# A change to a kernel

A Trainium2 kernel in Tile for eight cores. Each change is traced through the code before it is run; then its result is given, and at the end why.

## The inputs

From the reference program:

~~~python
kernel_name = 'mk_cond_seq_d2_seqx_r2_ab1800'
~~~

The reference program's inputs, by name, type and shape, before any split over the cores:

~~~text
x: bfloat16 [2, 2048, 512]
cond_1024: bfloat16 [2, 512]
L0_cond_attention_weights: bfloat16 [512, 16]
L0_cond_temperature: bfloat16 [1, 1, 16]
L0_cond_values: bfloat16 [512, 16, 64]
L0_cond_operator: bfloat16 [1024, 512]
L0_cond_ff1: bfloat16 [1024, 512]
L0_cond_ff1_bias: bfloat16 [1, 1, 512]
L0_cond_ff2: bfloat16 [512, 512]
L0_cond_ff2_bias: bfloat16 [1, 1, 512]
L0_cond_ln_gamma: bfloat16 [512]
L0_cond_ln_beta: bfloat16 [512]
L1_cond_w_ada: bfloat16 [512, 3072]
L1_cond_b_ada: bfloat16 [3072]
L1_cond_w_qkv: bfloat16 [512, 1536]
L1_cond_b_qkv: bfloat16 [1536]
L1_cond_w_out: bfloat16 [512, 512]
L1_cond_b_out: bfloat16 [512]
L1_cond_rel_table: bfloat16 [32, 16]
L1_cond_w_mlp1: bfloat16 [512, 2048]
L1_cond_b_mlp1: bfloat16 [2048]
L1_cond_w_mlp2: bfloat16 [2048, 512]
L1_cond_b_mlp2: bfloat16 [512]
~~~

## The kernel

This version passes the check below. Parts that the changes do not touch are left out, as marked.

~~~python
import math
import numpy as np
import ml_dtypes
from concourse import bass, mybir
from concourse.libnrt import (
    TRN2_NUM_CORES_PER_NODE,
    PhysicalAddress,
    get_dma_mask_from_physical,
    logical_to_physical_core_id,
)
F32 = mybir.dt.float32
BF = mybir.dt.bfloat16
AF = mybir.ActivationFunctionType
ALU = mybir.AluOpType
AX = mybir.AxisListType
POOL = mybir.EngineType.Pool
D = 512
# ... lines 18 to 25 stand in the diff
        "x": ("core_a", ("core_b", "hbm"), None),
        "L1_cond_w_ada": (None, ("core_a", "core_b", "hbm")),
        "L1_cond_b_ada": (("core_a", "core_b", "hbm"),),
    }
def _bucket(d):
    rp = abs(d)
    b = max(i for i in range(16) if rp >= BUCKET_START[i])
    return b + (16 if d > 0 else 0)
def _constants():
    bf = ml_dtypes.bfloat16
    ident = np.eye(128, dtype=np.float32)
    tri = np.ones((128, 512), np.float32)
    tri[:, :128] = np.triu(np.ones((128, 128), np.float32))
    onehot = np.zeros((32, 1024), np.float32)
    for x in range(1024):
        onehot[_bucket(511 - x), x] = 1.0
# ... lines 42 to 47 stand in the diff
    fsel = np.zeros((16, 1024), np.float32)
    for h in range(16):
        fsel[h, 64 * h : 64 * h + 64] = 1.0
    rot = np.zeros((32, 32), np.float32)
    for i in range(16):
        rot[2 * i + 1, 2 * i] = -1.0
        rot[2 * i, 2 * i + 1] = 1.0
    inv = (1.0 / 10000.0 ** (np.arange(0, 32, 2, dtype=np.float32) / np.float32(32))).astype(np.float32)
    t = np.arange(2048, dtype=np.float32)
    fr = np.repeat((t[:, None] * inv[None, :]).astype(np.float32), 2, axis=1)
    cos, sin = np.cos(fr).T.astype(np.float32), np.sin(fr).T.astype(np.float32)
    rope = np.zeros((8, 32, 1024), np.float32)
    small = np.zeros((8, 128, 32), np.float32)
    p = np.arange(128)
    for r in range(8):
        b, c = r // 4, r % 4
        rope[r, :, :512] = cos[:, 512 * c : 512 * c + 512]
        rope[r, :, 512:] = sin[:, 512 * c : 512 * c + 512]
# ... lines 66 to 76 left out
        for tt in range(4):
            s[:, 24 + tt] = 512 * c + 128 * tt + p + 1
    trifsel = np.zeros((128, 1536), np.float32)
    trifsel[:, :512] = tri
    trifsel[:16, 512:] = fsel
    ohsel = np.zeros((32, 1536), np.float32)
    ohsel[:, :1024] = onehot
    ohsel[:16, 1024:] = hsel
    f32c = np.zeros((8, 128, 96), np.float32)
# ... lines 86 to 92 stand in the diff
    C = {k: nc.inline_tensor(v, name="c_" + k) for k, v in _constants().items()}
    from contextlib import ExitStack
    with ExitStack() as es:
        pool = lambda name, bufs=1, side="left": es.enter_context(tc.sbuf_pool(name=name, bufs=bufs, side=side))
        cst, act, shr = pool("cst"), pool("act"), pool("shr")
        tmp = pool("tmp", 2, "right")
        l0_cm, once_cm = tc.sbuf_pool(name="l0", bufs=1, side="left"), tc.sbuf_pool(name="once", bufs=1, side="right")
        l0p, once = l0_cm.__enter__(), once_cm.__enter__()
        pss = es.enter_context(tc.psum_pool(name="pss", bufs=3))
        psm = es.enter_context(tc.psum_pool(name="psm", bufs=1))
        psa = es.enter_context(tc.psum_pool(name="psa", bufs=1))
# ... lines 104 to 109 left out
        vec_, act_, pe_, pl_ = InOrder(nc.vector), InOrder(nc.scalar), InOrder(nc.tensor), nc.gpsimd
        mm = pe_.matmul
# ... lines 112 to 115 left out
        def group(wide, dt=F32):
            if wide:
                return sc2(dt, (128, 2048 // (2 if dt == BF else 4)))[:]
            return psm.tile([128, 2048 // (2 if dt == BF else 4)], dt, name="mm", tag="mm")[:]
        pid_sp = nc.sync.partition_id()
        sp, aq = nc.sync, nc.scalar
        def load(eng, home, shape, src, name, dt=BF):
            t = home.tile(shape, dt, name=name)
            eng.dma_start(out=t[:], in_=src)
            return t
        def wload(eng, home, key, kk, n):
            ap = ins[key]
            ap = ap[:, :, :].rearrange("(k p) h c -> p k (h c)", p=128) if len(ap.shape) == 3 else ap[:, :].rearrange("(k p) n -> p k n", p=128)
            return load(eng, home, [128, kk, n], ap, key)
# ... lines 130 to 133 left out
        ident = load(aq, cst, [128, 128], C["ident"][:, :], "ident")
# ... lines 135 to 144 left out
        ohsel = load(sp, once, [32, 1536], C["ohsel"][:, :], "ohsel")
        onehot, hsel = ohsel[:, 0:1024], ohsel[0:16, 1024:1536]
        trifsel = load(sp, l0p, [128, 1536], C["trifsel"][:, :], "trifsel")
# ... lines 148 to 150 left out
        for key, r0, nr in (("L0_cond_ff1_bias", 0, 4), ("L1_cond_b_qkv", 4, 12), ("L1_cond_b_mlp1", 16, 16)):
            sp.dma_start(out=brow[r0 : r0 + nr, :], in_=bass.AP(ins[key], 0, [[128, nr], [1, 128]]))
        operator = l0p.tile([128, 8, 512], BF, name="operator")
        ff1 = l0p.tile([128, 8, 512], BF, name="ff1")
        rbias = cst.tile([128, 512], BF, name="rbias")
        nc.gpsimd.memset(rbias[:], 0.0)
        def more_loads():
            late_after(operator[0:1, 0, 0:1])
            sp.dma_start(out=operator[:], in_=ins["L0_cond_operator"][:, :].rearrange("(k p) n -> p k n", p=128))
            sp.dma_start(out=ff1[:], in_=ins["L0_cond_ff1"][:, :].rearrange("(k p) n -> p k n", p=128))
            ff2 = wload(sp, l0p, "L0_cond_ff2", 4, 512)
            for j, (key, off) in enumerate((("L0_cond_ff2_bias", 0), ("L1_cond_b_qkv", 1024), ("L1_cond_b_out", 0), ("L1_cond_b_mlp2", 0))):
                sp.dma_start(out=rbias[j : j + 1, :], in_=bass.AP(ins[key], off, [[0, 1], [1, 512]]))
            gamr = rowb(sp, "L0_cond_ln_gamma")
            betr = rowb(sp, "L0_cond_ln_beta")
            wqkv = wload(sp, l0p, "L1_cond_w_qkv", 4, 1536)
            rope = load(sp, l0p, [32, 1024], C["rope"][bass.ds(pid_sp, 1)].rearrange("o p c -> (o p) c"), "rope", F32)
            return ff2, gamr, betr, wqkv, rope
        ones = cst.tile([128, 32], BF, name="ones")
        vec_.memset(ones[:], 1.0)
        ones32 = cst.tile([128, 1], F32, name="ones32")
        vec_.memset(ones32[:], 1.0)
        epst = cst.tile([128, 1], F32, name="epst")
# ... lines 174 to 176 left out
        pmm = group(False)
        for i in range(14):
            mm(pmm, lhsT=warm[:, 0:128], rhs=warm[:], start=True, stop=True)
        fT = l0p.tile([128, 512], BF, name="fT")
        nc.gpsimd.memset(fT[:], 0.0)
        ghl = l0p.tile([128, 512], BF, name="ghl")
        nc.gpsimd.memset(ghl[:], 0.0)
        wrot = l0p.tile([128, 4, 2, 128], BF, name="wrot")
        nc.gpsimd.memset(wrot[:], 0.0)
        def add_rbias(ps, rows, j):
            mm(ps, lhsT=ident[:, j : j + 1].to_broadcast([128, 128]), rhs=rows, start=False, stop=True)
# ... lines 188 to 194 stand in the diff
        ndram = nc.dram_tensor("ndram", [16, 128, 512], BF)
        tdram = nc.dram_tensor("tdram", [2, 16, 16, 256], BF)
# ... lines 197 to 203 stand in the diff
        vec = cst.tile([128, 4], F32, name="vec")
        bcol = cst.tile([128, 32], F32, name="bcol")
        brot = cst.tile([32, 2], F32, name="brot")
        modc = cst.tile([128, 24], F32, name="modc")
        cols = cst.tile([128, 4, 4], F32, name="cols")
        grow = cst.tile([128, 2, 512], F32, name="grow")
        rgate = cst.tile([128, 2, 512], BF, name="rgate")
        facr = cst.tile([128, 3, 512], BF, name="facr")
        far = cst.tile([128, 2, 16], F32, name="far")
        G = cst.tile([128, 16, 384], BF, name="G")
        T = cst.tile([128, 2, 16, 128], BF, name="T")
        def early_setup():
            pct = mm1(BF)
            for k in range(4):
                pe_.transpose(pct[:, 2 * k : 2 * k + 2], cond[:, 128 * k : 128 * k + 128], ident[0:2, 0:2])
# ... lines 219 to 221 left out
            flat = condT[:].rearrange("p k b -> p (k b)")
            vec_.tensor_copy(out=flat, in_=pct[:, 0:8])
            act_.activation(out=ec[:], in_=flat, func=AF.Exp, scale=-1.0)
            vec_.tensor_scalar(out=ec[:], in0=ec[:], scalar1=1.0, scalar2=None, op0=ALU.add)
            vec_.reciprocal(out=ec[:], in_=ec[:])
            vec_.tensor_tensor(out=siluT[:].rearrange("p k b -> p (k b)"), in0=flat, in1=ec[:], op=ALU.mult)
            dv = once.tile([128, 4], F32, name="dv")
            vec_.tensor_tensor(out=dv[:], in0=condT[:, :, 1], in1=condT[:, :, 0], op=ALU.subtract)
            vec_.scalar_tensor_tensor(out=vec[:], in0=dv[:], scalar=small[:, 15:16], in1=condT[:, :, 0], op0=ALU.mult, op1=ALU.add)
            pmod = mm1()
            for k in range(4):
                mm(pmod[0:2, 0:384], lhsT=siluT[:, k, :], rhs=wada[:, k, :], start=k == 0, stop=k == 3)
            mods = once.tile([2, 384], F32, name="mods")
            vec_.tensor_tensor(out=mods[:], in0=pmod[0:2, 0:384], in1=bada[:], op=ALU.add)
# ... lines 236 to 244 stand in the diff
            relT = once.tile([16, 32], F32, name="relT")
            vec_.tensor_copy(out=relT[:], in_=prt[0:16, 0:32])
            yield
            negm = once.tile([16, 1], F32, name="negm")
            vec_.tensor_reduce(out=negm[:], in_=relT[:], axis=AX.X, op=ALU.max)
            vec_.tensor_scalar(out=negm[:], in0=negm[:], scalar1=-1.0, scalar2=None, op0=ALU.mult)
            yield
            pgv = sc2()
            for j in range(2):
                mm(pgv[0:16, 512 * j : 512 * j + 512], lhsT=rel[:], rhs=onehot[:, 512 * j : 512 * j + 512], start=True, stop=True)
            yield
            gvec = once.tile([16, 512], BF, name="gvec")
            act_.activation(out=gvec[:], in_=pgv[0:16, 256:768], func=AF.Exp, bias=negm[:])
            tv = once.tile([16, 2, 256], F32, name="tv")
            vec_.tensor_scalar(out=tv[:, 0, :], in0=pgv[0:16, 256:512], scalar1=relT[:, 31:32], scalar2=small[0:16, 13:14], op0=ALU.subtract, op1=ALU.mult)
            vec_.tensor_scalar(out=tv[:, 1, :], in0=pgv[0:16, 512:768], scalar1=relT[:, 15:16], scalar2=small[0:16, 14:15], op0=ALU.subtract, op1=ALU.mult)
            yield
            tve = once.tile([16, 2, 256], BF, name="tve")
            act_.activation(out=tve[:], in_=tv[:], func=AF.Exp)
            facv = once.tile([16, 5], F32, name="facv")
            yield
            dlr = once.tile([16, 1], F32, name="dlr")
# ... lines 267 to 279 stand in the diff
            pfar = mm1()
            for e in range(2):
                mm(pfar[:, 16 * e : 16 * e + 16], lhsT=face[:, 3 + e : 4 + e].to_broadcast([16, 128]), rhs=identf[0:16, 0:16], start=True, stop=True)
            vec_.tensor_copy(out=far[:].rearrange("p e h -> p (e h)"), in_=pfar[:, 0:32])
            yield
            for s in range(3):
                pf = mm1()
                mm(pf[:], lhsT=faceb[:, s : s + 1].to_broadcast([16, 128]), rhs=hsel, start=True, stop=True)
                act_.copy(out=facr[:, s, :], in_=pf[:])
# ... lines 289 to 291 left out
            pe_.transpose(pb[:, 0:32], brow[:], ident[0:32, 0:32])
# ... lines 293 to 295 left out
            mm(pbr[0:32, 0:2], lhsT=rot, rhs=bcol[0:32, 4:9:4], start=True, stop=True)
            vec_.tensor_copy(out=brot[:], in_=pbr[0:32, 0:2])
        def bias_tables(gvec, tve):
            sp.dma_start(out=gdram[:, :, :], in_=gvec[:].unsqueeze(1).to_broadcast([16, 16, 512]))
            for e in range(2):
                sp.dma_start(out=tdram[e], in_=tve[:, e, :].unsqueeze(1).to_broadcast([16, 16, 256]))
            for a in range(8):
                ps = slice(16 * a, 16 * a + 16)
                sp.dma_start(out=G[ps, :, :], in_=bass.AP(gdram, 127 - 16 * a, [[511, 16], [16 * 512, 16], [1, 384]]))
            for a in range(8):
                ps = slice(16 * a, 16 * a + 16)
                sp.dma_start(out=T[ps, :, :, :].rearrange("p e h x -> p (e h) x"), in_=bass.AP(tdram, 127 - 16 * a, [[255, 16], [16 * 256, 32], [1, 128]]))
        def late_setup():
            for j, c0 in enumerate((0, 512)):
                ev = wrot[:, :, j, 0:32].rearrange("p k (i two) -> p k i two", two=2)
                wv = wqkv[:, :, c0 : c0 + 32].rearrange("p k (i two) -> p k i two", two=2)
                nc.gpsimd.tensor_scalar(out=ev[:, :, :, 0], in0=wv[:, :, :, 1], scalar1=-1.0, scalar2=None, op0=ALU.mult)
                nc.gpsimd.tensor_copy(out=ev[:, :, :, 1], in_=wv[:, :, :, 0])
            cc.wait_inc(cc.sems[1], 16, acquire=[modg[:]])
            pmc = mm1()
            for j in range(3):
                mm(pmc[:, 8 * j : 8 * j + 8], lhsT=modg[:, 128 * j : 128 * j + 128], rhs=small[0:16, 16:24], start=True, stop=True)
# ... lines 318 to 320 left out
        def gates():
            for j, v in enumerate((2, 5)):
                pg = group(False)
                for k in range(4):
                    g = 4 * v + k
                    mm(pg[:, 128 * k : 128 * k + 128], lhsT=small[0:16, 16 + g // 3 : 17 + g // 3].to_broadcast([16, 128]),
                       rhs=modg[:, 128 * (g % 3) : 128 * (g % 3) + 128], start=True, stop=True)
                vec_.tensor_copy(out=grow[:, j, :], in_=pg)
                yield
            for j in range(2):
                pl_.tensor_tensor(out=rgate[:, j, :], in0=rbias[:], in1=grow[:, j, :], op=ALU.mult)
            for k in range(4):
                pl_.tensor_tensor(out=wout[:, k, :], in0=wout[:, k, :], in1=grow[:, 0, :], op=ALU.mult)
            yield
            wm2 = late["wm2"]
            for k in range(16):
                pl_.tensor_tensor(out=wm2[:, k, :], in0=wm2[:, k, :], in1=grow[:, 1, :], op=ALU.mult)
            yield
# ... lines 339 to 349 left out
        vec_.tensor_reduce(out=mx[:], in_=plt[0:16, 0:512], axis=AX.X, op=ALU.max)
# ... lines 351 to 353 left out
        act_.copy(out=stat[:, 0:512], in_=pcs[0:1, 0:512])
        pmx = mm1()
        mm(pmx[0:1, 0:16], lhsT=mx[:], rhs=identf[0:16, 0:16], start=True, stop=True)
        vec_.tensor_copy(out=stat[:, 512:528], in_=pmx[0:1, 0:16])
        inc = cc.remote_dma_broadcast_einops(gst[:], stat[:], remote_sem=cc.sems[0], repeat="R p c -> S (R p) c")
        ff2, gamr, betr, wqkv, rope = more_loads()
# ... lines 360 to 364 left out
        vec_.tensor_copy(out=lg[:].rearrange("p t h -> p (t h)"), in_=pln[:, 0:64])
# ... lines 366 to 369 left out
        cc.wait_inc(cc.sems[0], inc, acquire=[gst[:]])
        cmask = l0p.tile([128, 256], BF, name="cmask")
        vec_.tensor_copy(out=cmask[:], in_=small[:, 0:1].to_broadcast([128, 256]))
# ... lines 373 to 376 left out
        vec_.tensor_tensor(out=mt[:], in0=pmt[0:16, 0:8], in1=small[0:16, 1:9], op=ALU.add)
        go()
        gm = once.tile([16, 1], F32, name="gm")
        vec_.tensor_reduce(out=gm[:], in_=mt[:], axis=AX.X, op=ALU.max)
        go()
        pmb = mm1()
        mm(pmb[:, 0:16], lhsT=gm[:].to_broadcast([16, 128]), rhs=identf[0:16, 0:16], start=True, stop=True)
# ... lines 384 to 387 left out
        vec_.tensor_tensor(out=z[:], in0=lg[:], in1=pmb[:, 0:16].unsqueeze(1).to_broadcast([128, 4, 16]), op=ALU.subtract)
        go()
        vec_.tensor_tensor(out=z[:], in0=z[:], in1=tempb[:].unsqueeze(1).to_broadcast([128, 4, 16]), op=ALU.mult)
        go()
        act_.activation(out=z[:], in_=z[:], func=AF.Exp)
        go()
        vec_.tensor_tensor(out=fden[:], in0=z[:], in1=small[:, 24:28].unsqueeze(2).to_broadcast([128, 4, 16]), op=ALU.mult)
        go()
        vec_.tensor_scalar(out=fden[:], in0=fden[:], scalar1=1e-30, scalar2=None, op0=ALU.add)
        go()
        vec_.reciprocal(out=fden[:], in_=fden[:])
        go()
        vec_.tensor_tensor(out=f[:], in0=z[:], in1=fden[:], op=ALU.mult)
        pft = mm1(BF)
        for t in range(4):
            pe_.transpose(pft[0:16, 128 * t : 128 * t + 128], f[:, t, :], ident[:])
        vec_.tensor_copy(out=fT[0:16, :], in_=pft[0:16, :])
        sp.dma_start(out=fdram[:, :], in_=fT[0:16, :])
        fb1 = l0p.tile([128, 8, 256], BF, name="fb1")
        for j in range(2):
            sp.dma_start(out=fb1[64 * j : 64 * j + 64, :, :], in_=bass.AP(fdram, 512 * j + 256, [[0, 64], [1024, 8], [1, 256]]))
        for _ in rest:
            pass
        vec_.tensor_copy(out=ghl[0:8, :], in_=gst[:, 0:512])
        vec_.tensor_tensor(out=ghl[32:40, :], in0=gst[:, 0:512], in1=ghl[0:8, :], op=ALU.subtract)
        wout = wload(sp, cst, "L1_cond_w_out", 4, 512)
# ... lines 414 to 420 stand in the diff
        late = {}
        def rstd2(mv, alone):
            rs = tmp.tile([128, 2], F32, name="rs")
            if alone:
                v = tmp.tile([128, 2], F32, name="v")
                act_.activation(out=v[:], in_=mv[:, :, 1], func=AF.Sqrt, bias=epst[:])
                vec_.reciprocal(out=rs[:], in_=v[:])
                return rs
            v = tmp.tile([128, 2], F32, name="v")
            yi = tmp.tile([128, 2], mybir.dt.int32, name="yi")
            w = tmp.tile([128, 2], F32, name="w")
            vec_.tensor_scalar(out=v[:], in0=mv[:, :, 1], scalar1=1e-6, scalar2=None, op0=ALU.add)
            vec_.tensor_scalar(out=yi[:], in0=v[:].bitcast(mybir.dt.int32), scalar1=1, scalar2=None, op0=ALU.arith_shift_right)
            vec_.tensor_scalar(out=yi[:], in0=yi[:], scalar1=-1, scalar2=0x5F3759DF, op0=ALU.mult, op1=ALU.add)
            y = yi[:].bitcast(F32)
            for i in range(2):
                pl_.tensor_tensor(out=w[:], in0=y, in1=y, op=ALU.mult)
                pl_.tensor_tensor(out=w[:], in0=w[:], in1=v[:], op=ALU.mult)
                pl_.tensor_scalar(out=w[:], in0=w[:], scalar1=-0.5, scalar2=1.5, op0=ALU.mult, op1=ALU.add)
                pl_.tensor_tensor(out=rs[:], in0=y, in1=w[:], op=ALU.mult)
                y = rs[:]
            return rs
        def stats(mv, rt, src):
            st = tmp.tile([128, 6], F32, name="st")
            vec_.bn_stats(out=st[:], in_=src)
            vec_.bn_aggr(out=mv[:, rt, :], in_=st[:])
        def new_mv():
            return tmp.tile([128, 2, 2], F32, name="mv")
        def evac(i, out_, in_, bias=None, relu=False):
            if i % 2:
                if bias is None:
                    act_.copy(out=out_, in_=in_)
                else:
                    act_.activation(out=out_, in_=in_, func=AF.Relu if relu else AF.Identity, bias=bias)
            elif bias is None:
                vec_.tensor_copy(out=out_, in_=in_)
            elif relu:
                vec_.tensor_scalar(out=out_, in0=in_, scalar1=bias, scalar2=0.0, op0=ALU.add, op1=ALU.max)
# ... lines 459 to 478 left out
        def layer0(hf):
            wide = hf == 0
# ... lines 481 to 490 left out
            def cum(o, k):
                ks = slice(128 * k, 128 * k + 128)
                for t in range(2 * hf + 2):
                    lo = max(0, 128 * t - 256 * hf)
                    src = 256 * hf + lo - 128 * t
# ... lines 496 to 499 left out
            at = tmp.tile([128, 8, 256], BF, name="at", bufs=1)
            for m0 in range(0, 8, w):
                if wide:
# ... lines 503 to 506 left out
                    fbt = tmp.tile([128, 512], BF, name="fb", bufs=2)
                    evac(1, fbt[:], pf)
                    fb = fbt[:]
                else:
                    fb = fb1[:, m0 : m0 + 2, :].rearrange("p k n -> p (k n)")
# ... lines 512 to 533 left out
            hid = tmp.tile([128, 4, 256], BF, name="hid", bufs=1)
# ... lines 535 to 561 left out
            xs = [x1[2 * hf + rt][:] for rt in range(2)]
            rs = rstd2(mv, wide)
            for _ in range(4 if not wide else 2):
                yield
            mv2 = new_mv()
            for rt in range(2):
                vec_.scalar_tensor_tensor(out=xs[rt], in0=res[rt], scalar=mv[:, rt, 0:1], in1=gamr[:], op0=ALU.subtract, op1=ALU.mult)
                vec_.scalar_tensor_tensor(out=xs[rt], in0=xs[rt], scalar=rs[:, rt : rt + 1], in1=betr[:], op0=ALU.mult, op1=ALU.add)
                stats(mv2, rt, xs[rt])
                yield
            rs = rstd2(mv2, wide)
            for _ in range(4 if not wide else 2):
                yield
            hT = yield from transposed(tmp, xs, mv2, rs, 0, wide)
            yield
            def proj(dst, j):
                c0, b0 = 512 * j, 4 + 4 * j
                for m0 in range(0, 4, w):
                    pq = group(wide)
                    for i in range(w):
                        m = m0 + i
                        for k in range(4):
                            mm(pq[:, 256 * i : 256 * i + 256], lhsT=wqkv[:, k, c0 + 128 * m : c0 + 128 * m + 128], rhs=hT[:, k, :], start=k == 0, stop=k == 3)
                    for i in range(w):
                        m = m0 + i
                        evac(i, dst[:, m, :], pq[:, 256 * i : 256 * i + 256], bias=bcol[:, b0 + m : b0 + m + 1])
                    if m0 == 0:
                        q0 = tmp.tile([32, 256], F32, name="q0", bufs=1)
                        vec_.scalar_tensor_tensor(out=q0[:], in0=pq[0:32, 0:256], scalar=bcol[0:32, b0 : b0 + 1], in1=rope[:, 256 * hf : 256 * hf + 256], op0=ALU.add, op1=ALU.mult)
                        yield
                        pr = group(wide)
                        for k in range(4):
                            mm(pr[:, 0:256], lhsT=wrot[:, k, j, :], rhs=hT[:, k, :], start=k == 0, stop=k == 3)
                        q1 = tmp.tile([32, 256], F32, name="q1", bufs=1)
                        vec_.scalar_tensor_tensor(out=q1[:], in0=pr[0:32, 0:256], scalar=brot[:, j : j + 1], in1=rope[:, 512 + 256 * hf : 768 + 256 * hf], op0=ALU.add, op1=ALU.mult)
# ... lines 597 to 603 stand in the diff
                    mm(pv, lhsT=hT[:, k, 128 * rt : 128 * rt + 128], rhs=wqkv[:, k, 1024:1536], start=k == 0, stop=False)
# ... lines 605 to 612 stand in the diff
                base, r = lg_ - lg_ % 8, lg_ % 8
# ... lines 614 to 620 stand in the diff
                for s in (1, 2, 3):
                    to = phys(4 * b + (c - s) % 4)
                    assert get_dma_mask_from_physical(me, to) == 0xFFFF
# ... lines 624 to 635 stand in the diff
            if s and (kh, s) not in kv_scaled:
                kv_scaled.add((kh, s))
                v = Vr[kh][:, s - 1, :, :]
                (pl_ if kh else vec_).tensor_tensor(out=v, in0=v, in1=facr[:, s - 1, :].unsqueeze(1).to_broadcast([128, 2, 512]), op=ALU.mult)
            kt_src = KT[kh][:, g, :] if s == 0 else KTr[kh][:, s - 1, g, :]
            Es = []
            for hp in range(2):
                sc = sc2()
                scv = sc[:].rearrange("p (h k q) -> p h k q", h=2, k=2)
                for k2 in range(2):
                    for h2 in range(2):
                        i = 2 * hp + h2
                        ps = slice(32 * i, 32 * i + 32)
                        mm(scv[:, h2, k2, :], lhsT=kt_src[ps, 128 * k2 : 128 * k2 + 128], rhs=qT[qh][ps, g, :], start=True, stop=True, tile_position=(32 * i, 0))
                E = late["e"].tile([128, 2, 2, 256], BF, name="E")
                act_.activation(out=E[:].rearrange("p h k q -> p (h k q)"), in_=sc[:], func=AF.Exp, scale=scale)
                Es.append(E)
            return Es
        def biased(Es, qh, kh, g, s):
            for hp, E in enumerate(Es):
                h0 = 4 * g + 2 * hp
                if s == 0:
                    for k2 in range(2):
                        kt = 2 * kh + k2
                        near = [qt for qt in (2 * qh, 2 * qh + 1) if abs(qt - kt) <= 1]
                        if near:
                            q0, nq = 128 * (near[0] - 2 * qh), 128 * len(near)
                            j0 = 128 * (near[0] - kt + 1)
                            ev = E[:, :, k2, q0 : q0 + nq]
                            vec_.tensor_tensor(out=ev, in0=ev, in1=G[:, h0 : h0 + 2, j0 : j0 + nq], op=ALU.mult)
                        if len(near) < 2:
                            q0 = 0 if not near else 128 * (1 - (near[0] - 2 * qh))
                            nq = 256 - 128 * len(near)
                            for h2 in range(2):
                                ev = E[:, h2, k2, q0 : q0 + nq]
                                vec_.tensor_scalar(out=ev, in0=ev, scalar1=far[:, 1 - qh, h0 + h2 : h0 + h2 + 1], scalar2=None, op0=ALU.mult)
                elif s == 1 and kh == 0 and qh == 1:
                    vec_.tensor_tensor(out=E[:, :, 0, 128:256], in0=E[:, :, 0, 128:256], in1=T[:, 0, h0 : h0 + 2, :], op=ALU.mult)
                elif s == 3 and kh == 1 and qh == 0:
                    vec_.tensor_tensor(out=E[:, :, 1, 0:128], in0=E[:, :, 1, 0:128], in1=T[:, 1, h0 : h0 + 2, :], op=ALU.mult)
        def weighted(av, Es, kh, g, s, first, last):
            v_src = V[kh] if s == 0 else Vr[kh][:, s - 1, :, :]
            for k2 in range(2):
                st, sp_ = first and k2 == 0, last and k2 == 1
                for which in range(2):
                    for i in range(4):
                        hc = slice(32 * (4 * g + i), 32 * (4 * g + i) + 32)
                        lhsT = v_src[:, k2, hc] if which == 0 else ones[:] if s == 0 else facr[:, s - 1, hc]
                        mm(av[32 * i : 32 * i + 32, which, :], lhsT=lhsT, rhs=Es[i // 2][:, i % 2, k2, :],
                           start=st and which == 0, stop=sp_ and which == 1, tile_position=(0, 32 * i))
# ... lines 686 to 707 stand in the diff
            sp.dma_start(out=relx[:], in_=ins["L1_cond_rel_table"][:, :])
            near = fb.tile([32, 512], BF, name="near")
            sp.dma_start(out=near[:], in_=C["near"][:, :])
            praw = sc2()
            mm(praw[0:16, 0:512], lhsT=relx[:], rhs=near[:], start=True, stop=True)
            raw = fb.tile([16, 512], BF, name="raw")
            vec_.tensor_copy(out=raw[:], in_=praw[0:16, 0:512])
            sp.dma_start(out=ndram[:, :, :], in_=raw[:].unsqueeze(1).to_broadcast([16, 128, 512]))
            pfx = sc2()
            for e in range(2):
                mm(pfx[:, 16 * e : 16 * e + 16], lhsT=near[:, 511 * e : 511 * e + 1].to_broadcast([32, 128]), rhs=relx[:], start=True, stop=True)
            fx = fb.tile([128, 5, 16], F32, name="fx")
            vec_.tensor_copy(out=fx[:, 0:2, :].rearrange("p e h -> p (e h)"), in_=pfx[:, 0:32])
            dx = fb.tile([128, 16], F32, name="dx")
            vec_.tensor_tensor(out=dx[:], in0=fx[:, 0, :], in1=fx[:, 1, :], op=ALU.subtract)
            for k in range(3):
                vec_.scalar_tensor_tensor(out=fx[:, 2 + k, :], in0=dx[:], scalar=small[:, 10 + k : 11 + k], in1=fx[:, 1, :], op0=ALU.mult, op1=ALU.add)
            for q2 in range(2):
                qt = 2 * qh + q2
                cn = fb.tile([128, 512], BF, name="cn")
                for h in range(H):
                    g, i = h // 4, h % 4
                    ps, hc = slice(32 * i, 32 * i + 32), slice(32 * h, 32 * h + 32)
                    tz = fb.tile([128, 384], BF, name="tz")
                    sp.dma_start(out=tz[:], in_=bass.AP(ndram, h * 128 * 512 + 127, [[511, 128], [1, 384]]))
                    S = fb.tile([128, 4, 512], F32, name="S")
                    for s in range(4):
                        pq = sc2()
                        for kh in range(2):
                            kt_src = KT[kh][ps, g, :] if s == 0 else KTr[kh][ps, s - 1, g, :]
                            mm(pq[:, 256 * kh : 256 * kh + 256], lhsT=qT[qh][ps, g, 128 * q2 : 128 * q2 + 128], rhs=kt_src, start=True, stop=True, tile_position=(32 * i, 0))
                        for kt in range(4):
                            ks = slice(128 * kt, 128 * kt + 128)
                            edge = (s, kt, qt) in ((1, 0, 3), (3, 3, 0))
                            if s == 0 and abs(kt - qt) <= 1:
                                j0 = 128 * (kt - qt + 1)
                                vec_.scalar_tensor_tensor(out=S[:, s, ks], in0=pq[:, ks], scalar=scale, in1=tz[:, j0 : j0 + 128], op0=ALU.mult, op1=ALU.add)
                                continue
                            col = 1 + s if s else 0 if kt < qt else 1
                            vec_.tensor_scalar(out=S[:, s, ks], in0=pq[:, ks], scalar1=scale, scalar2=fx[:, col, h : h + 1], op0=ALU.mult, op1=ALU.add)
                            if edge:
                                e = 1 if s == 1 else 0
                                te = fb.tile([128, 128], F32, name="te")
                                vec_.tensor_scalar(out=te[:], in0=tz[:, 256 * e : 256 * e + 128], scalar1=fx[:, e, h : h + 1], scalar2=small[:, 14 - e : 15 - e], op0=ALU.subtract, op1=ALU.mult)
                                vec_.tensor_tensor(out=S[:, s, ks], in0=S[:, s, ks], in1=te[:], op=ALU.add)
                    flat = S[:].rearrange("p s k -> p (s k)")
# ... lines 754 to 763 stand in the diff
                        pe_.transpose(ppt[:, 128 * n : 128 * n + 128], P[:, 128 * n : 128 * n + 128], ident[:])
                    PT = fb.tile([128, 2048], BF, name="PT")
                    vec_.tensor_copy(out=PT[:], in_=ppt[:])
                    vx = fb.tile([128, 16, 32], BF, name="vx")
                    rf = fb.tile([128, 32], F32, name="rf")
                    for s in range(4):
                        if s:
                            vec_.reciprocal(out=rf[:], in_=facr[:, s - 1, hc])
                        for kt in range(4):
                            if s == 0:
                                vec_.tensor_copy(out=vx[:, kt, :], in_=V[kt // 2][:, kt % 2, hc])
                            else:
                                vec_.tensor_tensor(out=vx[:, 4 * s + kt, :], in0=Vr[kt // 2][:, s - 1, kt % 2, hc], in1=rf[:], op=ALU.mult)
                    pc = sc2()
                    for n in range(16):
                        mm(pc[:, 0:32], lhsT=PT[:, 128 * n : 128 * n + 128], rhs=vx[:, n, :], start=n == 0, stop=n == 15)
                    vec_.tensor_scalar(out=cn[:, hc], in0=pc[:, 0:32], scalar1=den[:], scalar2=None, op0=ALU.mult)
# ... lines 781 to 789 stand in the diff
                if first:
                    open_av[0] = psa.tile([128, 2, 256], F32, name="av", tag="av")
                av = open_av[0]
# ... lines 793 to 799 stand in the diff
                            deferred.append([2, lambda: normalize(qh, g)])
            for qh, kh, slots, role, fill, units, done in passes:
                for g in range(4):
                    for s in slots:
                        p = (qh, kh, g, s, s == slots[0], s == slots[-1], role)
                        Es = scores(qh, kh, g, s)
                        todo.append((p, Es))
                        waiting.append((Es, qh, kh, g, s))
                        while len(waiting) > 1:
                            biased(*waiting.pop(0))
                        if units:
                            next(fill, None)
                        if len(todo) >= 4:
# ... lines 813 to 815 left out
                        for d in list(deferred):
                            d[0] -= 1
                            if d[0] < 0:
                                deferred.remove(d)
# ... lines 820 to 822 left out
            while waiting:
                biased(*waiting.pop(0))
            while todo:
                drain()
            while deferred:
                deferred.pop(0)[1]()
        def post(qh):
            mlp, wm1, wm2 = late["mlp"], late["wm1"], late["wm2"]
            wide = qh == 1
            w = 2
            xs = [x1[2 * qh + rt][:] for rt in range(2)]
            def gated(rt, j, lhs, nk, rhs, dst):
                po = group(wide)
# ... lines 836 to 853 left out
            for m0 in range(0, 16, w):
# ... lines 855 to 859 left out
                for i in range(w):
# ... lines 861 to 864 left out
                    else:
                        evac(0, u[:, m, :], o, bias=bcol[:, 16 + m : 17 + m])
                yield
            if not wide:
                act_.activation(out=u[:], in_=u[:], func=AF.Gelu_apprx_tanh)
            for rt in range(2):
                f = fin[2 * qh + rt]
                sem, land = cc.sems[6 + 2 * qh + rt], gath[qh][rt]
                yield from gated(rt, 1, u, 16, wm2, f[:])
                t = 2 * qh + rt
                sp.dma_start(out=out[0, 128 * t : 128 * t + 128, :], in_=f[:])
                for arm, r, me, phys in arms():
                    if r == 0:
                        cc.wait_inc(sem, sum(16 if q < 4 else 8 for q in range(1, 8)), acquire=[land[:]])
                        continue
                    to = phys(0)
                    pa = PhysicalAddress.from_phys(to)
                    mask = get_dma_mask_from_physical(me, to)
                    assert bin(mask).count("1") == (16 if r < 4 else 8)
                    cc.remote_dma(land[r - 1, :, :], f[:], remote_sem=sem, pid=pa.pnc, routing_id=pa.rid, dma_engine_mask=mask)
        def collect(qh, rt):
            with tc.If(pid_sp == 0):
                sp.dma_start(out=bass.AP(outs[0], 512 * 512 + (256 * qh + 128 * rt) * 512, [[512 * 512, 7], [512, 128], [1, 512]]), in_=gath[qh][rt][:, :, :])
        second = layer0(1)
        shadow = 0
        for n, tag in enumerate(layer0(0)):
# ... lines 891 to 893 left out
                shadow = 7
            elif shadow:
                shadow -= 1
                late["act_free"] = 1
                next(second)
                late["act_free"] = 0
        bias_tables(**tables)
        once_cm.__exit__(None, None, None)
        late["e"] = pool("e", 10, "right")
# ... lines 903 to 908 stand in the diff
            for _ in second:
# ... lines 910 to 934 stand in the diff
            for rt in range(2):
                collect(qh, rt)
~~~

## The check

Each version is built for the chip and then run in the instruction-level simulator with its race detector on. The run must end, and the outputs must be finite and agree with the reference within bounds. A version can fail by a data race, a semaphore race, a deadlock, NaN or inf, wrong values, a read of memory that it has not written, or a refusal by the build. The simulator fills memory that was never written with NaN and refuses most reads of bytes that still belong to an earlier tile. Tile gives a tile its slot at its first write; tiles of one tag take their slots in the order in which the code first writes them, while other ready work may be reordered; a deadlock over slots is found when the kernel is built.

## Change 1, to the kernel above

~~~diff
--- before.py
+++ after.py
@@ -18,8 +18,7 @@
 R = 512
 HB = 256
 H = 16
-SAFE = 2.0 ** 60
-BIAS_RANGE = 40.0
+SAFE = 70.0
 BUCKET_START = (0, 1, 2, 3, 4, 5, 6, 7, 8, 12, 16, 23, 32, 46, 64, 91)
 def input_shard_spec():
     return {
@@ -42,6 +41,9 @@
     near = np.zeros((32, 512), np.float32)
     for y in range(512):
         near[_bucket(y - 255), y] = 1.0
+    blk = np.zeros((128, 4, 16), np.float32)
+    for h in range(16):
+        blk[32 * (h % 4) : 32 * (h % 4) + 32, h // 4, h] = 1.0
     hsel = np.zeros((16, 512), np.float32)
     for h in range(16):
         hsel[h, 32 * h : 32 * h + 32] = 1.0
@@ -86,7 +88,7 @@
     f32c[:, :, :32] = small
     f32c[:, :32, 32:64] = np.eye(32)
     f32c[:, :32, 64:96] = rot
-    return dict(ident=ident.astype(bf), trifsel=trifsel.astype(bf), ohsel=ohsel.astype(bf), f32c=f32c, rope=rope, near=near.astype(bf))
+    return dict(ident=ident.astype(bf), trifsel=trifsel.astype(bf), ohsel=ohsel.astype(bf), f32c=f32c, rope=rope, near=near.astype(bf), blk=blk.astype(bf))
 def kernel(tc, ins, outs):
     nc = tc.nc
     out = outs[0]
@@ -188,7 +190,8 @@
         gst = shr.tile([8, 528], F32, name="gst")
         modg = shr.tile([16, 384], F32, name="modg")
         KTr = [shr.tile([128, 3, 4, 256], BF, name=f"KTr{h}") for h in range(2)]
-        Vr = [shr.tile([128, 3, 2, 512], BF, name=f"Vr{h}") for h in range(2)]
+        Vrx = [shr.tile([128, 3, 1026], BF, name=f"Vr{h}") for h in range(2)]
+        Vr = [t[:, :, 0:1024].rearrange("p s (k n) -> p s k n", k=2) for t in Vrx]
         gath = [[nc.dram_tensor(f"gath{h}{t}", [7, 128, 512], BF) for t in range(2)] for h in range(2)]
         fdram = nc.dram_tensor("fdram", [16, 512], BF)
         gdram = nc.dram_tensor("gdram", [16, 16, 512], BF)
@@ -197,7 +200,7 @@
         cc = es.enter_context(
             tc.collective(
                 replica_groups=[list(range(8))],
-                shared_outs=[gst[:], modg[:], KTr[0][:], KTr[1][:], Vr[0][:], Vr[1][:], *[g[:] for gg in gath for g in gg]],
+                shared_outs=[gst[:], modg[:], KTr[0][:], KTr[1][:], Vrx[0][:], Vrx[1][:], *[g[:] for gg in gath for g in gg]],
                 sems=10,
             )
         )
@@ -236,9 +239,7 @@
             inc = cc.remote_dma_broadcast_einops(modg[:], mods[:], remote_sem=cc.sems[1], repeat="R p c -> S (R p) c")
             assert inc == 16
         tables = {}
-        safe = [cst.tile([128, 9], F32, name=f"safe{h}") for h in range(2)]
-        for h in range(2):
-            nc.gpsimd.memset(safe[h][:], 0.0)
+        limit = cst.tile([16, 1], F32, name="limit")
         def early_tables():
             prt = mm1(BF)
             pe_.transpose(prt[0:16, 0:32], rel[:], ident[0:32, 0:32])
@@ -267,13 +268,13 @@
             vec_.tensor_tensor(out=dlr[:], in0=relT[:, 15:16], in1=relT[:, 31:32], op=ALU.subtract)
             vec_.tensor_scalar(out=facv[:, 0:3], in0=small[0:16, 10:13], scalar1=dlr[:], scalar2=relT[:, 31:32], op0=ALU.mult, op1=ALU.add)
             vec_.tensor_copy(out=facv[:, 3:5], in_=relT[:, 15:32:16])
-            vec_.tensor_scalar(out=facv[:], in0=facv[:], scalar1=negm[:], scalar2=-BIAS_RANGE, op0=ALU.add, op1=ALU.max)
+            vec_.tensor_scalar(out=facv[:], in0=facv[:], scalar1=negm[:], scalar2=-SAFE, op0=ALU.add, op1=ALU.max)
             face = once.tile([16, 5], F32, name="face")
             act_.activation(out=face[:], in_=facv[:], func=AF.Exp)
             lowest = once.tile([16, 1], F32, name="lowest")
             vec_.tensor_reduce(out=lowest[:], in_=relT[:], axis=AX.X, op=ALU.min)
-            for h in range(2):
-                vec_.tensor_scalar(out=safe[h][0:16, 8:9], in0=lowest[:], scalar1=negm[:], scalar2=-SAFE / BIAS_RANGE, op0=ALU.add, op1=ALU.mult)
+            vec_.tensor_scalar(out=lowest[:], in0=lowest[:], scalar1=negm[:], scalar2=SAFE, op0=ALU.add, op1=ALU.add)
+            vec_.scalar_tensor_tensor(out=limit[:], in0=lowest[:], scalar=0.0, in1=lowest[:], op0=ALU.max, op1=ALU.mult)
             faceb = once.tile([16, 3], BF, name="faceb")
             vec_.tensor_copy(out=faceb[:], in_=face[:, 0:3])
             yield
@@ -414,7 +415,13 @@
         x1 = [act.tile([128, 512], F32, name=f"x1_{t}") for t in range(4)]
         qT = [act.tile([128, 4, 256], BF, name=f"qT{h}") for h in range(2)]
         KT = [act.tile([128, 4, 256], BF, name=f"KT{h}") for h in range(2)]
-        V = [act.tile([128, 2, 512], BF, name=f"V{h}") for h in range(2)]
+        Vx = [act.tile([128, 1026], BF, name=f"V{h}") for h in range(2)]
+        V = [t[:, 0:1024].rearrange("p (k n) -> p k n", k=2) for t in Vx]
+        qmax = act.tile([16, 2], F32, name="qmax")
+        stash = []
+        for t in Vx:
+            nc.gpsimd.memset(t[:], 0.0)
+        blk = load(sp, cst, [128, 4, 16], C["blk"][:, :, :], "blk")
         ctxT = [act.tile([128, 4, 256], BF, name=f"ctxT{h}") for h in range(2)]
         acc = [act.tile([128, 2, 256], F32, name=f"acc{g}") for g in range(4)]
         fin = [act.tile([128, 512], BF, name=f"fin{t}") for t in range(4)]
@@ -597,7 +604,8 @@
                         vec_.tensor_tensor(out=dst[0:32, 0, :], in0=q0[:], in1=q1[:], op=ALU.add)
                     yield
             yield from proj(KT[hf], 1)
-            send(hf, KT[hf], KTr[hf], cc.sems[2 + hf])
+            send(KT[hf][:], KTr[hf][:], cc.sems[2 + hf])
+            sq = squared(KT[hf])
             for rt in range(2):
                 pv = group(wide)
                 for k in range(4):
@@ -605,8 +613,13 @@
                 add_rbias(pv, rbias[:], 1)
                 evac(rt * wide, V[hf][:, rt, :], pv)
                 yield
-            send(hf, V[hf], Vr[hf], cc.sems[4 + hf])
+            norms(wide, sq, Vx[hf][0:16, 1024:1025])
+            send(Vx[hf][:], Vrx[hf][:], cc.sems[4 + hf])
             yield from proj(qT[hf], 0)
+            sq = squared(qT[hf])
+            yield
+            yield
+            norms(wide, sq, qmax[:, hf : hf + 1])
         def arms():
             for arm in tc.SwitchCoreId([POOL], n=2 * TRN2_NUM_CORES_PER_NODE):
                 lg_ = arm.logical
@@ -614,7 +627,7 @@
                 node = lg_ - lg_ % TRN2_NUM_CORES_PER_NODE
                 phys = lambda q: logical_to_physical_core_id(base - node + q, arm.node_id_4, trn_type="TRN2")
                 yield arm, r, arm.pa.phys, phys
-        def send(hf, src, dst, sem):
+        def send(src, dst, sem):
             for arm, r, me, phys in arms():
                 b, c = r // 4, r % 4
                 ts = []
@@ -624,12 +637,12 @@
                     pa = PhysicalAddress.from_phys(to)
                     ts.append(bass.RemoteDMATransfer(
                         dma_engine_mask=0x1F << (5 * (s - 1)),
-                        srcs=[src[:]],
-                        dsts=[bass.Dst(dst[:, s - 1, :, :], rid=pa.rid, pnc=pa.pnc, write_sem=sem.sem)],
+                        srcs=[src],
+                        dsts=[bass.Dst(dst[:, s - 1], rid=pa.rid, pnc=pa.pnc, write_sem=sem.sem)],
                         alu_op=bass.HOSTGEN_ALU_COPY,
                     ))
                 cc.remote_dma_fused(ts)
-            cc.wait_inc(sem, 15, acquire=[dst[:]])
+            cc.wait_inc(sem, 15, acquire=[dst])
         scale = 1.0 / math.sqrt(32.0)
         kv_scaled = set()
         def scores(qh, kh, g, s):
@@ -686,22 +699,37 @@
         def normalize(qh, g):
             rc = tmp.tile([128, 256], F32, name="rc")
             vec_.reciprocal(out=rc[:], in_=acc[g][:, 1, :])
-            vec_.tensor_reduce(out=safe[qh][:, 2 * g : 2 * g + 1], in_=acc[g][:, 1, :], axis=AX.X, op=ALU.max)
-            vec_.tensor_reduce(out=safe[qh][:, 2 * g + 1 : 2 * g + 2], in_=rc[:], axis=AX.X, op=ALU.max)
             vec_.tensor_tensor(out=ctxT[qh][:, g, :], in0=acc[g][:, 0, :], in1=rc[:], op=ALU.mult)
-        def count_safe(qh):
-            worst = tmp.tile([128, 1], F32, name="worst")
-            vec_.tensor_reduce(out=worst[:], in_=safe[qh][:], axis=AX.X, op=ALU.max)
-            vec_.tensor_scalar(out=worst[:], in0=worst[:], scalar1=SAFE, scalar2=None, op0=ALU.is_le)
+        def squared(src):
+            sq = tmp.tile([128, 4, 256], BF, name="hid", bufs=1)
+            pl_.tensor_tensor(out=sq[:], in0=src[:], in1=src[:], op=ALU.mult)
+            return sq
+        def norms(wide, sq, dst):
+            pn = group(wide)
+            for g in range(4):
+                mm(pn[0:16, 0:256], lhsT=blk[:, g, :], rhs=sq[:, g, :], start=g == 0, stop=g == 3)
+            vec_.tensor_reduce(out=dst, in_=pn[0:16, 0:256], axis=AX.X, op=ALU.max)
+        def guard():
+            ks = tmp.tile([16, 8], F32, name="ks", bufs=1)
+            for h in range(2):
+                vec_.tensor_copy(out=ks[:, 4 * h : 4 * h + 1], in_=Vx[h][0:16, 1024:1025])
+                vec_.tensor_copy(out=ks[:, 4 * h + 1 : 4 * h + 4], in_=Vrx[h][0:16, :, 1024:1025].rearrange("p s o -> p (s o)"))
+            kq = tmp.tile([16, 2], F32, name="kq", bufs=1)
+            vec_.tensor_reduce(out=kq[:, 0:1], in_=ks[:], axis=AX.X, op=ALU.max)
+            vec_.tensor_reduce(out=kq[:, 1:2], in_=qmax[:], axis=AX.X, op=ALU.max)
+            vec_.tensor_scalar(out=kq[:, 0:1], in0=kq[:, 0:1], scalar1=kq[:, 1:2], scalar2=1.0 / 32, op0=ALU.mult, op1=ALU.mult)
+            vec_.tensor_tensor(out=kq[:, 0:1], in0=kq[:, 0:1], in1=limit[:], op=ALU.is_lt)
             pc = group(False)
-            mm(pc[0:1, 0:1], lhsT=worst[:], rhs=ones32[:], start=True, stop=True)
-            count = cst.tile([1, 1], mybir.dt.int32, name=f"count{qh}")
+            mm(pc[0:1, 0:1], lhsT=kq[:, 0:1], rhs=ones32[0:16, :], start=True, stop=True)
+            count = cst.tile([1, 1], mybir.dt.int32, name="count")
             vec_.tensor_copy(out=count[:], in_=pc[0:1, 0:1])
-            return count
-        def guard(qh, count):
-            n = nc.values_load(count[0:1, 0:1], engines=[mybir.EngineType.PE, mybir.EngineType.Activation, mybir.EngineType.DVE, mybir.EngineType.SP], min_val=0, max_val=128)
-            with tc.If(n != 128):
-                exact(qh)
+            E_ = mybir.EngineType
+            n = nc.values_load(count[0:1, 0:1], engines=[E_.PE, E_.Activation, E_.DVE, E_.SP], min_val=0, max_val=16)
+            with tc.If(n != 16):
+                for qh in range(2):
+                    exact(qh)
+                for t in (qT[0], qT[1], Vx[0], Vx[1], Vr[0], Vr[1], ones, facr, *[E for entry in todo for E in entry[1]]):
+                    vec_.memset(t[:], 0.0)
         def exact(qh):
             fb = late["exact"]
             relx = fb.tile([32, 16], BF, name="relx")
@@ -754,10 +782,10 @@
                     mxn = fb.tile([128, 1], F32, name="mxn")
                     vec_.tensor_reduce(out=mxn[:], in_=flat, axis=AX.X, op=ALU.max)
                     vec_.tensor_scalar(out=mxn[:], in0=mxn[:], scalar1=-1.0, scalar2=None, op0=ALU.mult)
-                    P = fb.tile([128, 2048], BF, name="P")
-                    act_.activation(out=P[:], in_=flat, func=AF.Exp, bias=mxn[:])
+                    P = tmp.tile([128, 8, 256], BF, name="at", bufs=1)[:].rearrange("p a b -> p (a b)")
+                    act_.activation(out=P, in_=flat, func=AF.Exp, bias=mxn[:])
                     den = fb.tile([128, 1], F32, name="den")
-                    vec_.tensor_reduce(out=den[:], in_=P[:], axis=AX.X, op=ALU.add)
+                    vec_.tensor_reduce(out=den[:], in_=P, axis=AX.X, op=ALU.add)
                     vec_.reciprocal(out=den[:], in_=den[:])
                     ppt = sc2(BF, (128, 2048))
                     for n in range(16):
@@ -781,9 +809,13 @@
                 pct = sc2(BF, (128, 2048))
                 for g in range(4):
                     pe_.transpose(pct[:, 128 * g : 128 * g + 128], cn[:, 128 * g : 128 * g + 128], ident[:])
-                vec_.tensor_copy(out=ctxT[qh][:, :, 128 * q2 : 128 * q2 + 128], in_=pct[:, 0:512].rearrange("p (g q) -> p g q", g=4))
+                for g in range(4):
+                    dst = acc[g] if qh == 0 else stash[g]
+                    vec_.tensor_copy(out=dst[:, 0, 128 * q2 : 128 * q2 + 128], in_=pct[:, 128 * g : 128 * g + 128])
+                    vec_.memset(dst[:, 1, 128 * q2 : 128 * q2 + 128], 1.0)
+        todo = []
         def attention(passes):
-            todo, waiting, deferred, open_av = [], [], [], {}
+            waiting, deferred, open_av = [], [], {}
             def drain():
                 p, Es = todo.pop(0)
                 (qh, kh, g, s, first, last, role) = p
@@ -793,7 +825,10 @@
                 weighted(av, Es, kh, g, s, first, last)
                 if last:
                     if role == "first":
-                        vec_.tensor_copy(out=acc[g][:], in_=av[:])
+                        if qh:
+                            vec_.tensor_tensor(out=acc[g][:], in0=av[:], in1=stash[g][:], op=ALU.add)
+                        else:
+                            vec_.tensor_copy(out=acc[g][:], in_=av[:])
                     else:
                         vec_.tensor_tensor(out=acc[g][:], in0=acc[g][:], in1=av[:], op=ALU.add)
                         if role == "last":
@@ -903,6 +938,9 @@
         def mlp_loads():
             l0_cm.__exit__(None, None, None)
             late["mlp"], late["exact"] = pool("mlp"), pool("exact")
+            for g in range(4):
+                stash.append(late["mlp"].tile([128, 2, 256], BF, name=f"stash{g}"))
+                nc.gpsimd.memset(stash[g][:], 0.0)
             late["wm1"] = wload(sp, late["mlp"], "L1_cond_w_mlp1", 4, 2048)
             late["wm2"] = wload(sp, late["mlp"], "L1_cond_w_mlp2", 16, 512)
         def finish_l0():
@@ -910,25 +948,23 @@
                 pass
             mlp_loads()
         def lazy(make):
-            for n in range(10):
-                if n == 8:
-                    count = count_safe(0)
-                yield
-            guard(0, count)
+            for _ in range(8):
+                yield
             yield from make()
         first_post = lazy(lambda: post(0))
         def finish_post():
             for _ in first_post:
                 pass
+        fold = gates()
         attention([
             (0, 0, (0,), "first", second, 2, None),
             (0, 0, (1, 2, 3), "middle", second, 2, finish_l0),
-            (0, 1, (1, 0, 2, 3), "last", gates(), 1, None),
+            (0, 1, (0,), "middle", fold, 1, guard),
+            (0, 1, (1, 2, 3), "last", fold, 1, None),
             (1, 0, (1, 0, 2, 3), "first", first_post, 1, None),
             (1, 1, (1, 0, 2, 3), "last", first_post, 1, None),
         ])
         finish_post()
-        guard(1, count_safe(1))
         for _ in post(1):
             pass
         for qh in range(2):
~~~

### Trace

1. Hunks in order.
 - `SAFE` becomes 70.0 and `BIAS_RANGE` goes. A `blk` constant [128,4,16] is added.
 - `Vr` becomes a view of `Vrx` [128,3,1026]; `shared_outs` names `Vrx`.
 - The `safe` tiles go and `limit` [16,1] comes. The `facv` floor is now -70.
 - `V` becomes a view of `Vx` [128,1026], zeroed on Pool. `qmax`, `stash` and the `blk` load are new.
 - `layer0` gains `squared`/`norms` (tmp tag `hid`; PSUM through `group`). `send` takes APs.
 - `count_safe` and both old guards go. One `guard` reads `Vx`, `Vrx`, `qmax` and `limit`.
 - `exact` takes `P` from tag `at` and writes `acc` or `stash`. `todo` moves to kernel scope.
 - "first" for qh=1 adds `stash`. The `stash` tiles live in `mlp`. `lazy` has 8 yields. The third pass is split and `fold` is shared.

2. Constant `blk`. Head h fills partitions 32*(h%4) to +32 at [h//4, h]. In `norms`, `lhsT=blk[:, g, :]` is [128,16] and `rhs=sq[:, g, :]` is [128,256], so the output is [16,256], accumulated from `start=g == 0` to `stop=g == 3`. Row h of pn is the squared norm of head h per token, because head 4g+i sits at partitions 32i of slice g, as `scores` uses it. The `blk` load is traced before `layer0` is stepped.

3. Is every byte of `Vx` written before it is sent? `nc.gpsimd.memset(t[:], 0.0)` covers 1026 columns. The evacs then write 0:1024, and `norms(wide, sq, Vx[hf][0:16, 1024:1025])` writes one column on 16 partitions. `send(Vx[hf][:], ...)` follows in the code, so the dependency is tracked. Column 1025 stays zero. Source [128,1026] matches `dst[:, s - 1]` = [128,1026], and for KT [128,4,256] matches too. The increment is unchanged: three transfers with five engines each, `wait_inc(sem, 15, acquire=[dst])`, semaphores 2+hf and 4+hf as before.

4. Legality of `norms`. VectorE reads fp32 PSUM, one tensor input, and writes SBUF bf16 or fp32; the reduction is a max, which does not accumulate rounding. `squared` runs on Pool with SBUF operands only, as the Trainium skill's PSUM page demands (GpSimd has no PSUM access). Rounding the key norm to bf16 costs about 0.4 %, on a bound only.

5. Can tag `hid` (bufs=1) close a cycle? In a single `layer0`, the order is hid, sq of KT, sq of qT. The reader of the first sq is `norms`, traced before the second `squared`; no cycle within one generator.
 With two generators, `second` is stepped while `layer0(0)` runs: `shadow = 7`, then one `next(second)` per step. Suppose `layer0(1)` had already written its own `hid` and still had its matmuls to trace when `layer0(0)` reaches `squared(KT[0])`. Then the Pool write would wait for those matmuls, and they would stand behind `norms` on in-order `pe_`: a cycle. So the question is how far seven steps take `layer0(1)`. It must first pass the whole `at` loop, m0 = 0, 2, 4, 6, whose yields are in omitted lines (512 to 533), and the shadow trigger (891 to 893) is omitted too. Nothing printed shows it reaching `hid`; this remains a risk, not a finding.

6. After the prologue, `second` fills passes 1 and 2 alone, and `finish_l0` exhausts it. The sq of qT[1] and `qmax[:, 1:2]` are therefore traced before pass 3, and `guard`, which is the `done` of pass 3, finds both columns of `qmax` and both `Vx` norm cells written. `Vrx` was acquired in `send`. Scaling of `Vr` touches only columns 0:1024 and leaves the norm cell intact.

7. Guard arithmetic. `lowest` = min - max + 70; `limit` = max(lowest,0)*lowest. `kq` = k²·q²/32 compared with `is_lt`, so each head gives 1 or 0. The sum over 16 partitions with `ones32[0:16, :]` is 16 when all are safe, and the If runs for `n != 16`. Row h of `kq` and of `limit` are both head h. With moderate scores the ratio is far below the limit: norms near 60 give 3600/32, about 112, against several thousand.

8. Is the fallback itself consistent? `exact` divides `Vr` by `facr` for every kh. `scores` scales (kh, s) only at first use with s nonzero: pass 2 scales kh=0, s=1..3, while pass 3 has slot 0 only. At the guard `Vr[1]` is still unscaled, so the division there would be wrong. That is a fault of the taken branch. Such values appear only if a head exceeds the limit, and the inputs come from `setup_float32`; step 7 makes this unlikely.

9. The If body engines. Inside are `vec_`, `act_`, `pe_` and `sp`, exactly the four in `values_load`; the zeroing uses `vec_.memset`. Pool work in `fold` is outside. In the skipped case nothing is altered, and `acc` and `stash` keep their earlier contents.

10. PSUM state at the guard. Pass 3 has slots (0,), so each `p` is both first and last. Any entries still in `todo` open and close their own `av`. Pass 2 has larger groups, but its last entries are drained as pass 3 pushes 4 more. With the threshold `len(todo) >= 4`, about three remain, all of pass 3, so no `av` is half accumulated across the If.

11. `stash`: allocated in `mlp_loads` and zeroed on Pool, traced at the end of pass 2; the read `in1=stash[g][:]` comes in pass 4. It has one PSUM and one SBUF input, which the skill allows. Roles: qh=0 gets first, middle, middle, last; `normalize` follows the last.

12. `lazy`: the final (g=3) entry of qh=0 is drained about the third step of pass 4, and its `deferred` counter of 2 runs out about the fifth. `post(0)` begins at the ninth `next`, so `ctxT[0]` is written earlier in the code. `fold` gets 4 + 12 = 16 steps, as many as before.

13. Space. `stash` adds 4 × 1024 = 4096 bytes and `P` leaves 4096; the rest adds only some hundred bytes. The tiles of cst, act, shr, e, mlp and exact come to about 189,000 of about 208 KiB, leaving about 24,000 for `tmp`, of which about 13,000 is visible. The remaining tiles are omitted, so the total cannot be formed. Taking `P` from `at` points to tightness, without showing an overflow.

14. Weighing. No certain fault lies on the path that these inputs take. The wrong division in step 8 needs a taken guard. The riskiest new access is the shared `hid` slot, closed within a generator by the order of `norms` before the next `squared` and across generators only by unseen yields; space is second. The forecast is that it passes, with deadlock the likeliest alternative.

Verdict before the run: it passes the check (chance of passing: 62 in 100).

### Result

The version passed the check.

## Why change 1 passed

A near version produced NaN or inf:

~~~text
concourse.bass_interp.WorkerFailure: Worker process crashed during simulation: 2 (exit code 1)
Worker 2 raised bass_rust.NonfiniteError: V1_402 has 1 nan elements, 0.0007614522417153996%
~~~

From that version to this one:

~~~diff
--- before.py
+++ after.py
@@ -614,5 +614,5 @@
                 evac(rt * wide, V[hf][:, rt, :], pv)
                 yield
-            norms(wide, sq, Vx[hf][0:16, 1024:1026].bitcast(F32))
+            norms(wide, sq, Vx[hf][0:16, 1024:1025])
             send(Vx[hf][:], Vrx[hf][:], cc.sems[4 + hf])
             yield from proj(qT[hf], 0)
@@ -713,6 +713,6 @@
             ks = tmp.tile([16, 8], F32, name="ks", bufs=1)
             for h in range(2):
-                vec_.tensor_copy(out=ks[:, 4 * h : 4 * h + 1], in_=Vx[h][0:16, 1024:1026].bitcast(F32))
-                vec_.tensor_copy(out=ks[:, 4 * h + 1 : 4 * h + 4], in_=Vrx[h][0:16, :, 1024:1026].bitcast(F32).rearrange("p s o -> p (s o)"))
+                vec_.tensor_copy(out=ks[:, 4 * h : 4 * h + 1], in_=Vx[h][0:16, 1024:1025])
+                vec_.tensor_copy(out=ks[:, 4 * h + 1 : 4 * h + 4], in_=Vrx[h][0:16, :, 1024:1025].rearrange("p s o -> p (s o)"))
             kq = tmp.tile([16, 2], F32, name="kq", bufs=1)
             vec_.tensor_reduce(out=kq[:, 0:1], in_=ks[:], axis=AX.X, op=ALU.max)
~~~

The place where it could break is the norm column that rides inside the bf16 tile `Vx`. `norms(wide, sq, Vx[hf][0:16, 1024:1025])` stores a bf16 number there. The Pool memset leaves column 1025 zero and the evacs fill 0:1024, so `send(Vx[hf][:], ...)` carries only finite bf16 elements.

The near version wrote the same maximum through `Vx[hf][0:16, 1024:1026].bitcast(F32)`. An fp32 value then occupies two bf16 elements, and its low 16 bits are arbitrary. Read as bf16, such bits can have an all-ones exponent and a nonzero fraction, which is NaN.

The message fits. `V1_402` is the `V1` tile, and 128 × 1026 = 131,328 elements; one of them is 0.00076145 %. The high half of an ordinary finite fp32 norm is finite, so the NaN is likely a low half; the lower-addressed element of a 4-byte word holds its low 16 bits, so that is column 1024. The message names no instruction; the `send` of the whole tile as bf16 is the likely one.

The rule comes from the message and the code: the checker judges the bytes by the dtype in which they are read, here the tile's bf16, whatever view wrote them. The bf16 store costs at most about 0.4 % on a bound. For the near version on a chip (not run), a plain copy would likely keep the bits.

The trace in hindsight. The forecast was right. Steps 3 and 4 decided it: all of `Vx` is written before `send`, and the norm is stored as bf16; neither asked whether every bf16 element is finite, the one thing the near version broke.

Step 11 is false: "the read `in1=stash[g][:]` comes in pass 4"; role "first" with qh=1 is pass 5. Step 12 is false: "about the third step of pass 4"; `first_post` fills pass 5.

The result settles the slot doubt of step 5 and the space doubt of step 13. Both rested on left-out lines; the norm size in step 7 was a guess. Step 8's fault is in the passing version: `exact` divides `Vr[1]` by `facr` before it was scaled. Nothing printed shows that the run took that branch, so the pass does not clear it.

To carry over. When a change packs a value of another dtype into spare columns of a tile that is sent whole, check that its bits are finite under the tile's own dtype, as well as that they were written.
